# A change to a kernel

A Trainium2 kernel in raw Bass. Each change is traced through the code before it is run; then its result is given, and at the end why.

## The inputs

From the reference program:

~~~python
kernel_name = 'mk_adj_preln_d1_adj_512_c73bf2'
_drawn_inputs = setup_inputs
def setup_inputs(seed: int = 0):
    np.random.seed(seed)
    _w = jnp.asarray
    def _rec_inputs():
        import jax
        import jax.numpy as jnp
        _gk = jax.random.key(seed)
        x = -0.0002928 + 1 * jax.random.normal(jax.random.fold_in(_gk, 1), (16, 1024, 512), jnp.float32)
        _w = (1.0 + jnp.arange(1024, dtype=jnp.float32)) ** -0.5
        _w = _w / _w.mean()
        _pij = jnp.clip(0.0078125 * _w[:, None] * _w[None, :], 0.0, 1.0)
        _a = jax.random.uniform(jax.random.fold_in(_gk, 2), (1024, 1024)) < _pij
        _a = jnp.logical_or(_a, jnp.eye(1024, dtype=bool))
        _af = _a.astype(jnp.float32)
        adj = _af
        return x, adj
    x, adj = _rec_inputs()
    def _L0_gnn_setup():
        import jax, jax.numpy as jnp
        import numpy as np
        B, N, D = (4, 2048, 512)
        H, HD = (8, 64)
        key = jax.random.key(seed)
        ks = jax.random.split(key, 6)
        x = jax.random.normal(ks[0], (B, N, D), dtype=jnp.float32)
        adj = (jax.random.uniform(ks[1], (N, N)) < 0.1).astype(jnp.float32)
        adj = jnp.maximum(adj, jnp.eye(N, dtype=jnp.float32))
        s = 0.02
        Wq = jax.random.normal(ks[2], (D, H * HD), dtype=jnp.float32) * s
        Wk = jax.random.normal(ks[3], (D, H * HD), dtype=jnp.float32) * s
        Wv = jax.random.normal(ks[4], (D, H * HD), dtype=jnp.float32) * s
        bq = jnp.zeros((H * HD,), dtype=jnp.float32)
        bk = jnp.zeros((H * HD,), dtype=jnp.float32)
        bv = jnp.zeros((H * HD,), dtype=jnp.float32)
        return {'x': x, 'adj': adj, 'Wq': Wq, 'bq': bq, 'Wk': Wk, 'bk': bk, 'Wv': Wv, 'bv': bv}
    _L0_gnn_all = _L0_gnn_setup()
    _L0_gnn_in = {k: v for k, v in _L0_gnn_all.items() if k in ('Wq', 'bq', 'Wk', 'bk', 'Wv', 'bv', )}
    del _L0_gnn_all
    return {
        "x": x,
        "adj": adj,
        "L0_gnn_Wq": _L0_gnn_in["Wq"],
        "L0_gnn_bq": _L0_gnn_in["bq"],
        "L0_gnn_Wk": _L0_gnn_in["Wk"],
        "L0_gnn_bk": _L0_gnn_in["bk"],
        "L0_gnn_Wv": _L0_gnn_in["Wv"],
        "L0_gnn_bv": _L0_gnn_in["bv"],
    }
def setup_inputs(seed=0):
    import zlib
    import numpy as np
    out = dict(_drawn_inputs(seed))
    spreads = {'L0_gnn_bq': (0.0, 0.8), 'L0_gnn_bk': (0.0, 0.8), 'L0_gnn_bv': (0.0, 0.1)}
    factors = {'L0_gnn_Wq': 7.476, 'L0_gnn_Wk': 6.99}
    for name, (base, spread) in spreads.items():
        noise = np.random.default_rng([zlib.crc32(name.encode()), seed]).standard_normal(out[name].shape)
        drawn = base * np.exp(spread * noise) if base else spread * noise
        out[name] = jnp.asarray(drawn.astype(out[name].dtype))
    for name, factor in factors.items():
        out[name] = (out[name] * factor).astype(out[name].dtype)
    return out
~~~

## The kernel

This version passes the check below. Parts that the changes do not touch are left out, as marked.

~~~python
from contextlib import ExitStack
import numpy as np
import concourse.bass as bass
from concourse import mybir
F32 = mybir.dt.float32
F32R = mybir.dt.float32r
BF16 = mybir.dt.bfloat16
ALU = mybir.AluOpType
ACT = mybir.ActivationFunctionType
AX = mybir.AxisListType
P = 128
B, N, D, H = 16, 1024, 512, 8
HD = D // H
C = D // P
NB = N // P
PAIRS = H // 2
GROUPS = 2 * H
GB = NB // 2
UNITS = GROUPS * NB
SBLOCKS = H * NB
SCALE = float(HD) ** -0.5
EPS = 1e-5
MASKED = 1.0e9
HALF = N // 2
RING = 8
LEAD = 5
LAG = 2
QK_SLOTS = ((4, 6), (8, 9), (12, 14), (16, 17))
QK_START = {32 * p + s: (p, k) for p in range(PAIRS) for k, (s, _) in enumerate(QK_SLOTS)}
QK_AT = {32 * p + s: (p, k) for p in range(PAIRS) for k, (_, s) in enumerate(QK_SLOTS)}
HT_SLOTS = (83, 84, 86, 88, 92, 94, 96, 103)
HT_AT = {s: t for t, s in enumerate(HT_SLOTS)}
STATS_AT = {s - 4: t for t, s in enumerate(HT_SLOTS)}
V_FROM = UNITS - 6
V_AT = {V_FROM + j: (1, j) for j in range(6)} | {0: (0, 6), 1: (0, 7)}
V_SPLIT_AT = {s + 1: v for s, v in V_AT.items() if s + 1 < UNITS} | {0: (0, 5)}
XLN = 3
XLN_USES = [len(range(r, NB, XLN)) for r in range(XLN)]
def some(n):
    return not (isinstance(n, int) and n <= 0)
def adj_preln_kernel(nc, x, adj, Wq, bq, Wk, bk, Wv, bv, out):
    with ExitStack() as ctx:
        def sb(name, shape, dt=F32):
            return ctx.enter_context(nc.sbuf_tensor(name, shape, dt))
        def sem(name):
            return ctx.enter_context(nc.semaphore(name))
        wqk_dram = nc.dram_tensor("wqk_split", [PAIRS, P, 2 * C * 2 * P], F32, kind="Internal").ap()
        probs = sb("probs", [P, RING, N])
        mask = sb("mask", [P, NB, N], BF16)
        hT = sb("hT", [P, 2, C, N], F32R)
        vs = sb("vs", [P, NB, H, 2 * HD], F32R)
# ... lines 52 to 57 left out
        wv = sb("wv", [P, 2, C, D], F32R)
        wqk = sb("wqk", [P, 2, C, 2, P], F32R)
        pT = sb("pT", [P, 2, 2, GB * P], F32R)
        oT = sb("oT", [P, GB * P])
        xres = sb("xres", [P, 2, NB, P])
        xln = sb("xln", [P, XLN, D])
        proj = sb("proj", [P, HALF])
        vb = sb("vb", [P, D])
        bv_all = sb("bv_all", [P, D])
        bqk = sb("bqk", [P, 2, PAIRS])
        ident = sb("ident", [P, P])
        yparts = sb("yparts", [P, GB, 2, HD])
        y = sb("y", [P, GB, HD])
        negmax = sb("negmax", [P, RING])
        rowsum = sb("rowsum", [P, 2 * RING])
        rinv = sb("rinv", [P, 2, GB])
        bn = sb("bn", [P, XLN, nc.vector.BN_STATS_DIM])
        mv = sb("mv", [P, XLN, 2])
        rstd = sb("rstd", [P, XLN])
        negmean = sb("negmean", [P, XLN])
        minus_half = sb("minus_half", [P, 1])
        stage = probs[:, 0:6, :].rearrange("p a n -> p (a n)").rearrange(
            "p (w c n) -> p w c n", w=3, c=C)
        wqk_stage = vs[:, :, :, :].rearrange("p a h d -> p (a h d)").rearrange(
            "p (r w c l n) -> p r w c l n", r=PAIRS, w=2, c=C, l=2)
        S = ctx.enter_context(nc.psum_tensor("S", [P, 2, N], F32))
        T = ctx.enter_context(nc.psum_tensor("T", [P, 2, GB * P], F32))
        O = ctx.enter_context(nc.psum_tensor("O", [P, GB * P], F32))
        misc = ctx.enter_context(nc.psum_tensor("misc", [P, D], F32))
        w_in, adj_in, b_in = sem("w_in"), sem("adj_in"), sem("b_in")
        wv_split, wqk_split, wqk_stored = sem("wv_split"), sem("wqk_split"), sem("wqk_stored")
        w_hi, w_used = sem("w_hi"), sem("w_used")
        mask_made, mask_zero, consts, ident_zero = sem("mask_made"), sem("mask_zero"), sem("consts"), sem("ident_zero")
        bias_made = sem("bias_made")
        wqk_in = sem("wqk_in")
        xln_in = [sem(f"xln_in{r}") for r in range(XLN)]
        xres_in = [sem(f"xres_in{r}") for r in range(2)]
        stored = [sem(f"stored{r}") for r in range(2)]
        bn_done, mv_done, ln_part, ln_done = sem("bn_done"), sem("mv_done"), sem("ln_part"), sem("ln_done")
        h_turned, h_hi, h_lo = sem("h_turned"), sem("h_hi"), sem("h_lo")
        qk_mm, qk_evac, qk_ready = sem("qk_mm"), sem("qk_evac"), sem("qk_ready")
        qk_high, k_own, k_natural = sem("qk_high"), sem("k_own"), sem("k_natural")
        v_mm, v_biased, v_hi, v_ready = sem("v_mm"), sem("v_biased"), sem("v_hi"), sem("v_ready")
# ... lines 101 to 103 left out
        o_copied, o_turned, y_summed, y_scaled, y_added = (
            sem("o_copied"), sem("o_turned"), sem("y_summed"), sem("y_scaled"), sem("y_added"))
        dve_passed, gp_passed, sp_passed = sem("dve_passed"), sem("gp_passed"), sem("sp_passed")
        block = ctx.enter_context(nc.Block())
        def qk_buffers(pair, second):
            if not second:
                return qA[:, :], k1A[:, :], k2A[:, :]
            r = pair % 2
            return qB[:, r, :], k1B[:, r, :], k2B[:, r, :]
        def before(b, slot, is_y, last):
            uses = []
            for s in range(slot + 1):
                if s in V_AT and not (last and s >= V_FROM):
# ... lines 117 to 120 left out
                    uses.append((s, False, qk_evac, 4 * (PAIRS * b + p + 1) + k + 1))
                if s in HT_AT and not last:
                    uses.append((s, False, h_lo, NB * (b + 1) + HT_AT[s] + 1))
                if s % NB == LAG:
                    uses.append((s, True, y_copied, GROUPS * b + s // NB))
            at = [n for n, use in enumerate(uses) if use[:2] == (slot, is_y)][0]
            if at == 0:
                return v_biased, NB * b + 6
            return uses[at - 1][2:]
        @block.sync
        def _(sp):
            def load_xln(b, t):
                sp.sem_inc(sp_passed)
                sp.dma_start(xln[:, t % XLN, :], x[b, t * P:(t + 1) * P, :]).then_inc(xln_in[t % XLN], 16)
            def load_xres(b, p):
                sp.sem_inc(sp_passed)
                src = x[b].rearrange("(i t) c -> t i c", t=P)[:, :, p * P:(p + 1) * P]
                sp.dma_start(xres[:, p % 2], src).then_inc(xres_in[p % 2], 16)
            def load_wqk(p):
                sp.dma_start(wqk[:].rearrange("p w c l n -> p (w c l n)").bitcast(F32),
                             wqk_dram[p]).then_inc(wqk_in, 16)
            def store(b, p):
                sp.sem_inc(sp_passed)
                dst = out[b].rearrange("(i t) c -> t i c", t=P)[:, :, p * P:(p + 1) * P]
                sp.dma_start(dst, xres[:, p % 2]).then_inc(stored[p % 2], 16)
            for t in range(XLN):
                sp.dma_start(xln[:, t, :], x[0, t * P:(t + 1) * P, :]).then_inc(xln_in[t], 16)
            for w, src in enumerate((Wq, Wk, Wv)):
                sp.dma_start(stage[:, w], src.rearrange("(c p) n -> p c n", p=P)).then_inc(w_in, 16)
            for w, src in enumerate((bq, bk)):
                sp.dma_start(bqk[:, w, :], src.rearrange("(r p) -> p r", p=P),
                             allow_slow_non_contiguous=True).then_inc(b_in, 16)
            sp.dma_start(bv_all[:], bv.partition_broadcast(P)).then_inc(b_in, 16)
            sp.wait_ge(wqk_split, 4)
            sp.dma_start(wqk_dram.rearrange("r p n -> p r n"),
                         wqk_stage.rearrange("p r w c l n -> p r (w c l n)").bitcast(F32)).then_inc(wqk_stored, 16)
            sp.wait_ge(w_used, 1)
            sp.dma_start(probs[:, :, :], adj.rearrange("(i p) n -> p i n", p=P)).then_inc(adj_in, 16)
            sp.wait_ge(wqk_stored, 16)
            load_wqk(0)
            for t in range(XLN, NB):
                sp.wait_ge(h_turned, t - XLN + 1)
                load_xln(0, t)
            for p in range(2):
                load_xres(0, p)
            sp.wait_ge(qk_mm, 4)
            load_wqk(1)
            def body(b, first=False, last=False):
                for p in range(PAIRS):
                    if not (first and p == 0):
# ... lines 171 to 184 left out
                        load_wqk((p + 2) % PAIRS)
                    if last:
                        continue
                    if p == 1:
                        sp.wait_ge(h_turned, NB * (b + 1))
                        for t in range(XLN):
                            load_xln(b + 1, t)
                    if p == 2:
# ... lines 193 to 204 left out
        def _(gp):
            gp.memset(ident[:], 0.0).then_inc(ident_zero, 1)
            gp.memset(minus_half[:], -0.5).then_inc(ident_zero, 1)
            gp.wait_ge(ident_zero, 2)
            gp.affine_select(out=ident[:], in_=ident[:], compare_op=ALU.not_equal, fill=1.0, base=0,
                             pattern=[[-1, P]], channel_multiplier=1).then_inc(consts, 1)
            def normalise(b, t):
                r, n = t % XLN, NB * b + t
                gp.wait_ge(mv_done, n + 1)
                gp.sem_inc(gp_passed)
                gp.tensor_scalar(rstd[:, r:r + 1], mv[:, r, 1:2], EPS, None, ALU.add).then_inc(ln_part, 1)
                gp.tensor_scalar(negmean[:, r:r + 1], mv[:, r, 0:1], -1.0, None, ALU.mult).then_inc(ln_part, 1)
                gp.wait_ge(ln_part, 3 * n + 2)
                gp.tensor_tensor(rstd[:, r:r + 1], rstd[:, r:r + 1], minus_half[:], ALU.pow).then_inc(ln_part, 1)
                gp.wait_ge(ln_part, 3 * n + 3)
                gp.sem_inc(gp_passed)
                gp.tensor_scalar(xln[:, r, :], xln[:, r, :], negmean[:, r:r + 1], rstd[:, r:r + 1],
                                 ALU.add, ALU.mult).then_inc(ln_done, 1)
            def split_v(b, j):
                gp.wait_ge(v_hi, NB * b + j + 1)
                v3 = vs[:, j, :, :].bitcast(F32)
                gp.tensor_tensor(vs[:, j, :, HD:], vb[:].rearrange("p (h d) -> p h d", h=H),
                                 v3[:, :, :HD], ALU.subtract).then_inc(v_ready, 1)
            def k_low(b, p, k):
# ... lines 229 to 231 left out
                for second in range(2):
                    _, k1, k2 = qk_buffers(p, second)
                    rows = slice(HD * second, HD * second + HD)
                    gp.tensor_tensor(k2[rows, cols], proj[rows, :], k1[rows, cols].bitcast(F32),
                                     ALU.subtract).then_inc(k_natural, 1)
                    gp.wait_ge(k_natural, n + 1 + second)
                gp.sem_inc(gp_passed)
            def finish(b, g):
                n, p = GROUPS * b + g, (g // 4) % 2
                if some(n):
                    gp.wait_ge(y_added, n)
                gp.wait_ge(y_copied, n + 1)
                gp.tensor_tensor(y[:], yparts[:, :, 0], yparts[:, :, 1], ALU.add).then_inc(y_summed, 1)
                gp.wait_ge(inverted, n + 1)
                gp.wait_ge(y_summed, n + 1)
                gp.tensor_tensor(y[:], y[:], rinv[:, g % 2, :].unsqueeze(2).to_broadcast([P, GB, HD]),
                                 ALU.mult).then_inc(y_scaled, 1)
                gp.wait_ge(y_scaled, n + 1)
                if g % 4 == 0:
                    gp.wait_ge(xres_in[p], 16 * (2 * b + (g // 8) + 1))
                cols = HD * ((g // 2) % 2)
                dst = xres[:, p, GB * (g % 2):GB * (g % 2) + GB, cols:cols + HD]
                gp.tensor_tensor(dst, dst, y[:], ALU.add).then_inc(y_added, 1)
            for t in range(NB):
                normalise(0, t)
            for k in (0, 2):
                k_low(0, 0, k)
            for j in range(5):
                split_v(0, j)
            def body(b, first=False, last=False):
                for u in range(UNITS):
                    if u in STATS_AT and not last:
                        normalise(b + 1, STATS_AT[u])
                    if u in V_SPLIT_AT and not (last and u > V_FROM):
                        nxt, j = V_SPLIT_AT[u]
                        split_v(b + nxt, j)
                    if u - 1 in QK_AT and QK_AT[u - 1][1] % 2 == 0 and not (
                            last and QK_AT[u - 1][0] == PAIRS - 1):
                        k_low(b, QK_AT[u - 1][0] + 1, QK_AT[u - 1][1])
                    if u % NB == LAG and not (first and u == LAG):
                        if u == LAG:
                            finish(b - 1, GROUPS - 1)
                        else:
                            finish(b, u // NB - 1)
# ... lines 276 to 281 left out
        def _(pe):
            def turn_h(b, t, free=None):
                pe.wait_ge(ln_done, NB * b + t + 1)
                if free:
                    pe.wait_ge(*free)
                for c in range(C):
                    mm = pe.transpose(misc[:, c * P:(c + 1) * P], xln[:, t % XLN, c * P:(c + 1) * P], ident[:])
                mm.then_inc(h_turned, 1)
            def project_qk(b, p, k, part, free=None):
                w, half = 1 - k % 2, k // 2
                pair = PAIRS * b + p
                cols = slice(half * HALF, (half + 1) * HALF)
                if part == 0:
                    pe.wait_ge(h_lo, NB * (b + p // PAIRS) + GB * (half + 1))
                    pe.wait_ge(wqk_in, 16 * (pair + 1))
                    pe.wait_ge(*free)
                parts = [(c, wl, hl) for c in range(C) for wl, hl in ((0, 0), (0, 1), (1, 0))]
                count = len(parts) // 2
                for n in range(part * count, (part + 1) * count):
                    c, wl, hl = parts[n]
                    mm = pe.matmul(misc[:], wqk[:, w, c, wl, :], hT[:, hl, c, cols],
                                   start=n == 0, stop=n == len(parts) - 1)
                if part == 1:
                    mm.then_inc(qk_mm, 1)
            def project_v(b, j, free):
                pe.wait_ge(h_lo, NB * (b + 1))
                pe.wait_ge(*free)
                if isinstance(b, int) and b == 0:
                    pe.wait_ge(wv_split, 1)
                parts = [(c, wl, hl) for c in range(C) for wl, hl in ((0, 0), (1, 0), (0, 1))]
                for n, (c, wl, hl) in enumerate(parts):
                    mm = pe.matmul(misc[:], hT[:, hl, c, j * P:(j + 1) * P], wv[:, wl, c, :],
                                   start=n == 0, stop=n == len(parts) - 1)
                mm.then_inc(v_mm, 1)
# ... lines 316 to 376 left out
            for k in range(4):
                project_qk(0, 0, k, 0, (qk_evac, k) if k else (h_lo, NB))
                project_qk(0, 0, k, 1)
            for s in range(LEAD):
                score(0, s)
            for j in range(6):
                project_v(0, j, (v_biased, j) if j else (qk_evac, 4))
            def body(b, first=False, last=False):
                for u in range(UNITS):
                    if u % NB == LAG:
                        fill(b, u, last)
                        turn_probs(b, u)
                        score_ahead(b, u, last)
                        contract(b, u - LAG)
# ... lines 391 to 410 left out
        def _(act):
# ... lines 412 to 417 left out
            def copy_y(b, g):
                n = GROUPS * b + g
                act.wait_ge(o_turned, n + 1)
                if some(n):
                    act.wait_ge(y_summed, n)
                act.copy(yparts[:].rearrange("p i l d -> p (i l d)"), misc[:]).then_inc(y_copied, 1)
            def probs_hi(b, u):
                n = UNITS * b + u
# ... lines 426 to 438 left out
            def evacuate_qk(b, p, k):
                w, pair = 1 - k % 2, PAIRS * b + p
                act.wait_ge(qk_mm, 4 * pair + k + 1)
                if some(4 * pair + k):
                    act.wait_ge(qk_ready, 4 * pair + k)
                if k % 2:
                    act.wait_ge(k_natural, 4 * pair + k + 1)
                act.activation(proj[:], misc[:], ACT.Identity, bias=bqk[:, w, p % PAIRS:p % PAIRS + 1],
                               scale=-SCALE if w == 0 else 1.0).then_inc(qk_evac, 1)
            def high(b, p, k, second):
                cols = slice(k // 2 * HALF, (k // 2 + 1) * HALF)
                q, k1, _ = qk_buffers(p, second)
                at = HD if second else 0
                if not second:
                    act.wait_ge(qk_evac, 4 * (PAIRS * b + p) + k + 1)
                if k % 2:
                    act.copy(q[at:at + HD, cols], proj[at:at + HD, :]).then_inc(qk_high, 1)
                else:
                    act.copy(k1[HD - at:2 * HD - at, cols], proj[at:at + HD, :]).then_inc(qk_high, 1)
            def h_high(b, t):
                act.wait_ge(h_turned, NB * b + t + 1)
                act.activation(hT[:, 0, :, t * P:(t + 1) * P], misc[:].rearrange("p (c n) -> p c n", c=C),
                               ACT.Relu).then_inc(h_hi, 1)
            def v_high(b, j):
                act.wait_ge(v_biased, NB * b + j + 1)
                used = UNITS * (b - 1) + UNITS - NB + j + 1
                if some(used):
                    act.wait_ge(contracted, used)
                act.copy(vs[:, j, :, :HD], vb[:].rearrange("p (h d) -> p h d", h=H)).then_inc(v_hi, 1)
# ... lines 468 to 471 left out
                evacuate_qk(0, 0, k)
                high(0, 0, k, 0)
                high(0, 0, k, 1)
            for s in range(LEAD - 1):
                exponential(0, s)
            act.wait_ge(wqk_stored, 16)
            for j in range(5):
                v_high(0, j)
            def body(b, first=False, last=False):
                for u in range(UNITS):
                    if u == 1 and not first:
# ... lines 483 to 513 left out
        def _(dve):
            def stats(b, t):
                r, n = t % XLN, NB * b + t
                dve.wait_ge(xln_in[r], 16 * (XLN_USES[r] * b + t // XLN + 1))
                if some(n - XLN + 1):
                    dve.wait_ge(ln_done, n - XLN + 1)
                dve.bn_stats(bn[:, r, :], xln[:, r, :]).then_inc(bn_done, 1)
                dve.wait_ge(bn_done, n + 1)
                dve.sem_inc(dve_passed)
                dve.bn_aggr(mv[:, r, :], bn[:, r, :]).then_inc(mv_done, 1)
            def h_low(b, t):
                dve.wait_ge(h_hi, NB * b + t + 1)
                cols = slice(t * P, (t + 1) * P)
                dve.scalar_tensor_tensor(hT[:, 1, :, cols], misc[:].rearrange("p (c n) -> p c n", c=C), 0.0,
                                         hT[:, 0, :, cols].bitcast(F32), ALU.max, ALU.subtract).then_inc(h_lo, 1)
            def k_high(b, p, k):
# ... lines 530 to 532 left out
                for second in range(2):
                    _, k1, _ = qk_buffers(p, second)
                    rows = slice(HD * second, HD * second + HD)
                    dve.tensor_copy(k1[rows, cols], proj[rows, :]).then_inc(k_own, 1)
            def low_across(b, p, k, second):
                n = 4 * (PAIRS * b + p) + k
                cols = slice(k // 2 * HALF, (k // 2 + 1) * HALF)
                q, k1, k2 = qk_buffers(p, second)
                hi, lo = (q, q) if k % 2 else (k1, k2)
                at = HD if second else 0
                if k % 2:
                    dve.wait_ge(qk_high, 2 * n + 1 + second)
                else:
                    dve.wait_ge(k_own, n + 1 + second)
                    if second:
                        dve.wait_ge(qk_high, 2 * n + 2)
                        dve.wait_ge(k_natural, n + 2)
                done = dve.tensor_tensor(lo[HD - at:2 * HD - at, cols], proj[at:at + HD, :],
                                         hi[at:at + HD, cols].bitcast(F32), ALU.subtract)
                if second:
                    done.then_inc(qk_ready, 1)
            def bias_v(b, j):
                n = NB * b + j
                dve.wait_ge(v_mm, n + 1)
                if some(n):
                    dve.wait_ge(v_ready, n)
                dve.tensor_tensor(vb[:], misc[:], bv_all[:], ALU.add).then_inc(v_biased, 1)
            def shift(b, s):
                n = SBLOCKS * b + s
                dve.wait_ge(scored, n + 1)
                dve.sem_inc(dve_passed)
                dve.tensor_tensor_reduce(S[:, s % 2, :], S[:, s % 2, :], mask[:, s % NB, :], 1.0,
                                         3.0e38, ALU.add, ALU.min,
                                         negmax[:, s % RING:s % RING + 1]).then_inc(shifted, 1)
# ... lines 567 to 570 left out
            def invert(b, g):
                n, r = GROUPS * b + g, g % 2
                if some(n - 1):
                    dve.wait_ge(y_added, n - 1)
                dve.wait_ge(exped, GB * (n + 1))
                at = GB * g % (2 * RING)
                dve.reciprocal(rinv[:, r, :], rowsum[:, at:at + GB]).then_inc(inverted, 1)
            dve.wait_ge(b_in, 48)
            dve.tensor_scalar(bqk[:, 0, :], bqk[:, 0, :], -SCALE, None, ALU.mult).then_inc(bias_made, 1)
            dve.wait_ge(w_in, 48)
            for w in range(2):
                src = stage[:, w].rearrange("p c (r n) -> p c r n", r=PAIRS)
                for r in range(PAIRS):
                    hi = dve.tensor_copy(wqk_stage[:, r, w, :, 0, :], src[:, :, r, :])
                hi.then_inc(w_hi, 1)
            dve.tensor_copy(wv[:, 0], stage[:, 2]).then_inc(w_hi, 1)
            dve.wait_ge(w_hi, 3)
            for w in range(2):
                src = stage[:, w].rearrange("p c (r n) -> p c r n", r=PAIRS)
                for r in range(PAIRS):
                    lo = dve.tensor_tensor(wqk_stage[:, r, w, :, 1, :], src[:, :, r, :],
                                           wqk_stage[:, r, w, :, 0, :].bitcast(F32), ALU.subtract)
                lo.then_inc(wqk_split, 2)
            dve.tensor_tensor(wv[:, 1], stage[:, 2], wv[:, 0].bitcast(F32), ALU.subtract).then_inc(wv_split, 1)
            dve.wait_ge(wv_split, 1)
            dve.sem_inc(w_used, 1)
            for t in range(NB):
                stats(0, t)
                if t >= 1:
                    h_low(0, t - 1)
            h_low(0, NB - 1)
            dve.wait_ge(adj_in, 16)
            for i in range(NB):
                last = dve.tensor_scalar(mask[:, i, :], probs[:, i, :], 0.0, MASKED, ALU.is_equal, ALU.mult)
            last.then_inc(mask_made, 1)
            dve.wait_ge(mask_made, 1)
            for k in range(4):
                if k % 2 == 0:
                    k_high(0, 0, k)
                low_across(0, 0, k, 0)
                low_across(0, 0, k, 1)
            for s in range(LEAD):
                shift(0, s)
            for j in range(6):
                bias_v(0, j)
            def body(b, first=False, last=False):
                for u in range(UNITS):
                    if u == LAG and not first:
                        invert(b - 1, GROUPS - 1)
                    if u > LAG and u % NB == LAG:
                        invert(b, u // NB - 1)
                    v_now = u in V_AT and not (last and u >= V_FROM)
                    if v_now and u % NB == LAG:
                        bias_v(b + V_AT[u][0], V_AT[u][1])
                    probs_low(b, u)
                    s = u // 2 + LEAD
                    if u % 2 == 0 and s < SBLOCKS:
                        shift(b, s)
                    if u % 2 == 0 and s >= SBLOCKS and not last:
                        shift(b + 1, s - SBLOCKS)
                    if v_now and u % NB != LAG:
                        bias_v(b + V_AT[u][0], V_AT[u][1])
                    for ago in range(1, 4):
                        if u - ago in QK_AT and not (last and QK_AT[u - ago][0] == PAIRS - 1):
                            p, k = QK_AT[u - ago]
                            if ago == 1 and k % 2 == 0:
                                k_high(b, p + 1, k)
                            second = ago - 1 if k % 2 else ago - 2
                            if second in (0, 1):
                                low_across(b, p + 1, k, second)
                    if u - 1 in HT_AT and not last:
                        h_low(b + 1, HT_AT[u - 1])
                    if u in STATS_AT and not last:
                        stats(b + 1, STATS_AT[u])
            body(0, first=True)
# ... lines 646 to 649 left out
_INS = ["x", "adj", "L0_gnn_Wq", "L0_gnn_bq", "L0_gnn_Wk", "L0_gnn_bk", "L0_gnn_Wv", "L0_gnn_bv"]
def kernel(**inputs):
# ... lines 652 to 655 left out
    for name in _INS:
        a = np.ascontiguousarray(inputs[name])
        arrays[f"in_{name}"] = a
        args.append(nc.dram_tensor(f"in_{name}", a.shape, mybir.dt.from_np(a.dtype), kind="ExternalInput").ap())
    args.append(nc.dram_tensor("out_0", (B, N, D), F32, kind="ExternalOutput").ap())
# ... lines 661 to 664 left out
~~~

## The check

Each version is built for the chip and then run in the instruction-level simulator with its race detector on. The run must end, and the outputs must be finite and agree with the reference within bounds. A version can fail by a data race, a semaphore race, a deadlock, NaN or inf, wrong values, a read of memory that it has not written, or a refusal by the build. The simulator fills memory that was never written with NaN and refuses most reads of bytes that still belong to an earlier tile.

## Change 1, to the kernel above

~~~diff
--- before.py
+++ after.py
@@ -28,12 +28,14 @@
 QK_SLOTS = ((4, 6), (8, 9), (12, 14), (16, 17))
 QK_START = {32 * p + s: (p, k) for p in range(PAIRS) for k, (s, _) in enumerate(QK_SLOTS)}
 QK_AT = {32 * p + s: (p, k) for p in range(PAIRS) for k, (_, s) in enumerate(QK_SLOTS)}
-HT_SLOTS = (83, 84, 86, 88, 92, 94, 96, 103)
+HT_SLOTS = (83, 85, 87, 89, 91, 93, 95, 97)
 HT_AT = {s: t for t, s in enumerate(HT_SLOTS)}
-STATS_AT = {s - 4: t for t, s in enumerate(HT_SLOTS)}
-V_FROM = UNITS - 6
-V_AT = {V_FROM + j: (1, j) for j in range(6)} | {0: (0, 6), 1: (0, 7)}
-V_SPLIT_AT = {s + 1: v for s, v in V_AT.items() if s + 1 < UNITS} | {0: (0, 5)}
+NORM_AT = {s - 3: t for t, s in enumerate(HT_SLOTS)}
+STATS_AT = {(22 if t < GB else 54) + 4 * (t % GB): t for t in range(NB)}
+V_FROM = UNITS - 5
+V_EARLY = UNITS - V_FROM
+V_AT = {V_FROM + j: (1, j) for j in range(V_EARLY)} | {0: (0, 5), 1: (0, 6), 3: (0, 7)}
+V_SPLIT_AT = {s + 1: v for s, v in V_AT.items() if s + 1 < UNITS} | {0: (0, V_EARLY - 1)}
 XLN = 3
 XLN_USES = [len(range(r, NB, XLN)) for r in range(XLN)]
 def some(n):
@@ -61,32 +63,35 @@
         oT = sb("oT", [P, GB * P])
         xres = sb("xres", [P, 2, NB, P])
         xln = sb("xln", [P, XLN, D])
-        proj = sb("proj", [P, HALF])
+        proj = sb("proj", [P, 2, HALF])
         vb = sb("vb", [P, D])
         bv_all = sb("bv_all", [P, D])
         bqk = sb("bqk", [P, 2, PAIRS])
         ident = sb("ident", [P, P])
         yparts = sb("yparts", [P, GB, 2, HD])
-        y = sb("y", [P, GB, HD])
         negmax = sb("negmax", [P, RING])
         rowsum = sb("rowsum", [P, 2 * RING])
         rinv = sb("rinv", [P, 2, GB])
         bn = sb("bn", [P, XLN, nc.vector.BN_STATS_DIM])
-        mv = sb("mv", [P, XLN, 2])
-        rstd = sb("rstd", [P, XLN])
-        negmean = sb("negmean", [P, XLN])
+        mv = sb("mv", [P, NB, 2])
+        rstd = sb("rstd", [P, NB])
+        negmean = sb("negmean", [P, NB])
         minus_half = sb("minus_half", [P, 1])
         stage = probs[:, 0:6, :].rearrange("p a n -> p (a n)").rearrange(
             "p (w c n) -> p w c n", w=3, c=C)
-        wqk_stage = vs[:, :, :, :].rearrange("p a h d -> p (a h d)").rearrange(
-            "p (r w c l n) -> p r w c l n", r=PAIRS, w=2, c=C, l=2)
+        wqk_stage = vs[:, 0:6, :, :].rearrange("p a h d -> p (a h d)").rearrange(
+            "p (r w c l n) -> p r w c l n", r=PAIRS - 1, w=2, c=C, l=2)
+        x0 = [probs[:, 6:8, :].rearrange("p a (t n) -> p (a t) n", n=D),
+              xres[:, :, :, :].rearrange("p a i c -> p (a i c)").rearrange("p (t n) -> p t n", n=D)]
         S = ctx.enter_context(nc.psum_tensor("S", [P, 2, N], F32))
         T = ctx.enter_context(nc.psum_tensor("T", [P, 2, GB * P], F32))
         O = ctx.enter_context(nc.psum_tensor("O", [P, GB * P], F32))
         misc = ctx.enter_context(nc.psum_tensor("misc", [P, D], F32))
-        w_in, adj_in, b_in = sem("w_in"), sem("adj_in"), sem("b_in")
+        w_in, adj_in = [sem(f"w_in{w}") for w in range(3)], [sem(f"adj_in{i}") for i in range(4)]
+        x0_in, b_in = [sem(f"x0_in{i}") for i in range(2)], sem("b_in")
         wv_split, wqk_split, wqk_stored = sem("wv_split"), sem("wqk_split"), sem("wqk_stored")
-        w_hi, w_used = sem("w_hi"), sem("w_used")
+        w0_split = sem("w0_split")
+        w_hi = sem("w_hi")
         mask_made, mask_zero, consts, ident_zero = sem("mask_made"), sem("mask_zero"), sem("consts"), sem("ident_zero")
         bias_made = sem("bias_made")
         wqk_in = sem("wqk_in")
@@ -110,6 +115,8 @@
                 return qA[:, :], k1A[:, :], k2A[:, :]
             r = pair % 2
             return qB[:, r, :], k1B[:, r, :], k2B[:, r, :]
+        def x_tile(b, t):
+            return xln[:, t % XLN, :] if some(b) else x0[t // GB][:, t % GB, :]
         def before(b, slot, is_y, last):
             uses = []
             for s in range(slot + 1):
@@ -121,11 +128,11 @@
                     uses.append((s, False, qk_evac, 4 * (PAIRS * b + p + 1) + k + 1))
                 if s in HT_AT and not last:
                     uses.append((s, False, h_lo, NB * (b + 1) + HT_AT[s] + 1))
-                if s % NB == LAG:
+                if s % NB == LAG and some(GROUPS * b + s // NB):
                     uses.append((s, True, y_copied, GROUPS * b + s // NB))
             at = [n for n, use in enumerate(uses) if use[:2] == (slot, is_y)][0]
             if at == 0:
-                return v_biased, NB * b + 6
+                return v_biased, NB * b + V_EARLY
             return uses[at - 1][2:]
         @block.sync
         def _(sp):
@@ -143,27 +150,35 @@
                 sp.sem_inc(sp_passed)
                 dst = out[b].rearrange("(i t) c -> t i c", t=P)[:, :, p * P:(p + 1) * P]
                 sp.dma_start(dst, xres[:, p % 2]).then_inc(stored[p % 2], 16)
-            for t in range(XLN):
-                sp.dma_start(xln[:, t, :], x[0, t * P:(t + 1) * P, :]).then_inc(xln_in[t], 16)
-            for w, src in enumerate((Wq, Wk, Wv)):
-                sp.dma_start(stage[:, w], src.rearrange("(c p) n -> p c n", p=P)).then_inc(w_in, 16)
+            for i in range(2):
+                src = x[0, i * HALF:(i + 1) * HALF].rearrange("(t p) n -> p t n", p=P)
+                sp.dma_start(x0[i], src).then_inc(x0_in[i], 16)
+            for w, src in ((1, Wk), (0, Wq), (2, Wv)):
+                sp.dma_start(stage[:, w], src.rearrange("(c p) n -> p c n", p=P)).then_inc(w_in[w], 16)
             for w, src in enumerate((bq, bk)):
                 sp.dma_start(bqk[:, w, :], src.rearrange("(r p) -> p r", p=P),
                              allow_slow_non_contiguous=True).then_inc(b_in, 16)
             sp.dma_start(bv_all[:], bv.partition_broadcast(P)).then_inc(b_in, 16)
-            sp.wait_ge(wqk_split, 4)
-            sp.dma_start(wqk_dram.rearrange("r p n -> p r n"),
-                         wqk_stage.rearrange("p r w c l n -> p r (w c l n)").bitcast(F32)).then_inc(wqk_stored, 16)
-            sp.wait_ge(w_used, 1)
-            sp.dma_start(probs[:, :, :], adj.rearrange("(i p) n -> p i n", p=P)).then_inc(adj_in, 16)
-            sp.wait_ge(wqk_stored, 16)
-            load_wqk(0)
-            for t in range(XLN, NB):
-                sp.wait_ge(h_turned, t - XLN + 1)
-                load_xln(0, t)
+            adj_blocks = adj.rearrange("(i p) n -> p i n", p=P)
+            def load_adj(i):
+                sp.dma_start(probs[:, 2 * i:2 * i + 2, :], adj_blocks[:, 2 * i:2 * i + 2]).then_inc(adj_in[i], 16)
+            sp.wait_ge(h_turned, GB)
+            load_adj(3)
+            sp.wait_ge(wqk_split, 2)
+            load_adj(0)
+            load_adj(1)
+            sp.dma_start(wqk_dram[0], wqk[:].rearrange("p w c l n -> p (w c l n)").bitcast(F32)
+                         ).then_inc(wqk_stored, 16)
+            sp.dma_start(wqk_dram[1:].rearrange("r p n -> p r n"),
+                         wqk_stage.rearrange("p r w c l n -> p r (w c l n)").bitcast(F32)
+                         ).then_inc(wqk_stored, 16)
+            sp.wait_ge(wv_split, 1)
+            load_adj(2)
+            sp.wait_ge(h_turned, NB)
             for p in range(2):
                 load_xres(0, p)
             sp.wait_ge(qk_mm, 4)
+            sp.wait_ge(wqk_stored, 32)
             load_wqk(1)
             def body(b, first=False, last=False):
                 for p in range(PAIRS):
@@ -185,8 +200,15 @@
                         load_wqk((p + 2) % PAIRS)
                     if last:
                         continue
+                    if p < 2:
+                        for t in range(p * GB, (p + 1) * GB):
+                            if t < XLN:
+                                sp.wait_ge(h_turned, NB * (b + 1))
+                            else:
+                                sp.wait_ge(bn_done, NB * (b + 1) + t - XLN + 1)
+                            load_xln(b + 1, t)
                     if p == 1:
-                        sp.wait_ge(h_turned, NB * (b + 1))
+                        sp.wait_ge(bn_done, NB * (b + 2))
                         for t in range(XLN):
                             load_xln(b + 1, t)
                     if p == 2:
@@ -208,17 +230,22 @@
             gp.wait_ge(ident_zero, 2)
             gp.affine_select(out=ident[:], in_=ident[:], compare_op=ALU.not_equal, fill=1.0, base=0,
                              pattern=[[-1, P]], channel_multiplier=1).then_inc(consts, 1)
-            def normalise(b, t):
-                r, n = t % XLN, NB * b + t
+            def spread(b, t):
+                n = NB * b + t
                 gp.wait_ge(mv_done, n + 1)
                 gp.sem_inc(gp_passed)
-                gp.tensor_scalar(rstd[:, r:r + 1], mv[:, r, 1:2], EPS, None, ALU.add).then_inc(ln_part, 1)
-                gp.tensor_scalar(negmean[:, r:r + 1], mv[:, r, 0:1], -1.0, None, ALU.mult).then_inc(ln_part, 1)
+                gp.tensor_scalar(rstd[:, t:t + 1], mv[:, t, 1:2], EPS, None, ALU.add).then_inc(ln_part, 1)
+                gp.tensor_scalar(negmean[:, t:t + 1], mv[:, t, 0:1], -1.0, None, ALU.mult).then_inc(ln_part, 1)
                 gp.wait_ge(ln_part, 3 * n + 2)
-                gp.tensor_tensor(rstd[:, r:r + 1], rstd[:, r:r + 1], minus_half[:], ALU.pow).then_inc(ln_part, 1)
-                gp.wait_ge(ln_part, 3 * n + 3)
+                gp.tensor_tensor(rstd[:, t:t + 1], rstd[:, t:t + 1], minus_half[:], ALU.pow).then_inc(ln_part, 1)
+            def normalise(b, t):
+                r = t % XLN
+                if some(b):
+                    gp.wait_ge(xln_in[r], 16 * (XLN_USES[r] * (2 * b - 1) + t // XLN + 1))
+                gp.wait_ge(ln_part, 3 * (NB * b + t + 1))
                 gp.sem_inc(gp_passed)
-                gp.tensor_scalar(xln[:, r, :], xln[:, r, :], negmean[:, r:r + 1], rstd[:, r:r + 1],
+                tile = x_tile(b, t)
+                gp.tensor_scalar(tile, tile, negmean[:, t:t + 1], rstd[:, t:t + 1],
                                  ALU.add, ALU.mult).then_inc(ln_done, 1)
             def split_v(b, j):
                 gp.wait_ge(v_hi, NB * b + j + 1)
@@ -232,36 +259,39 @@
                 for second in range(2):
                     _, k1, k2 = qk_buffers(p, second)
                     rows = slice(HD * second, HD * second + HD)
-                    gp.tensor_tensor(k2[rows, cols], proj[rows, :], k1[rows, cols].bitcast(F32),
+                    gp.tensor_tensor(k2[rows, cols], proj[rows, k % 2, :], k1[rows, cols].bitcast(F32),
                                      ALU.subtract).then_inc(k_natural, 1)
                     gp.wait_ge(k_natural, n + 1 + second)
                 gp.sem_inc(gp_passed)
             def finish(b, g):
                 n, p = GROUPS * b + g, (g // 4) % 2
-                if some(n):
-                    gp.wait_ge(y_added, n)
+                y = yparts[:, :, 0]
                 gp.wait_ge(y_copied, n + 1)
-                gp.tensor_tensor(y[:], yparts[:, :, 0], yparts[:, :, 1], ALU.add).then_inc(y_summed, 1)
+                gp.tensor_tensor(y, y, yparts[:, :, 1], ALU.add).then_inc(y_summed, 1)
                 gp.wait_ge(inverted, n + 1)
                 gp.wait_ge(y_summed, n + 1)
-                gp.tensor_tensor(y[:], y[:], rinv[:, g % 2, :].unsqueeze(2).to_broadcast([P, GB, HD]),
+                gp.tensor_tensor(y, y, rinv[:, g % 2, :].unsqueeze(2).to_broadcast([P, GB, HD]),
                                  ALU.mult).then_inc(y_scaled, 1)
                 gp.wait_ge(y_scaled, n + 1)
                 if g % 4 == 0:
                     gp.wait_ge(xres_in[p], 16 * (2 * b + (g // 8) + 1))
                 cols = HD * ((g // 2) % 2)
                 dst = xres[:, p, GB * (g % 2):GB * (g % 2) + GB, cols:cols + HD]
-                gp.tensor_tensor(dst, dst, y[:], ALU.add).then_inc(y_added, 1)
+                gp.tensor_tensor(dst, dst, y, ALU.add).then_inc(y_added, 1)
+            for t in range(NB):
+                spread(0, t)
             for t in range(NB):
                 normalise(0, t)
             for k in (0, 2):
                 k_low(0, 0, k)
-            for j in range(5):
+            for j in range(V_EARLY - 1):
                 split_v(0, j)
             def body(b, first=False, last=False):
                 for u in range(UNITS):
                     if u in STATS_AT and not last:
-                        normalise(b + 1, STATS_AT[u])
+                        spread(b + 1, STATS_AT[u])
+                    if u in NORM_AT and not last:
+                        normalise(b + 1, NORM_AT[u])
                     if u in V_SPLIT_AT and not (last and u > V_FROM):
                         nxt, j = V_SPLIT_AT[u]
                         split_v(b + nxt, j)
@@ -285,7 +315,7 @@
                 if free:
                     pe.wait_ge(*free)
                 for c in range(C):
-                    mm = pe.transpose(misc[:, c * P:(c + 1) * P], xln[:, t % XLN, c * P:(c + 1) * P], ident[:])
+                    mm = pe.transpose(misc[:, c * P:(c + 1) * P], x_tile(b, t)[:, c * P:(c + 1) * P], ident[:])
                 mm.then_inc(h_turned, 1)
             def project_qk(b, p, k, part, free=None):
                 w, half = 1 - k % 2, k // 2
@@ -293,7 +323,10 @@
                 cols = slice(half * HALF, (half + 1) * HALF)
                 if part == 0:
                     pe.wait_ge(h_lo, NB * (b + p // PAIRS) + GB * (half + 1))
-                    pe.wait_ge(wqk_in, 16 * (pair + 1))
+                    if some(pair):
+                        pe.wait_ge(wqk_in, 16 * pair)
+                    else:
+                        pe.wait_ge(w0_split, 2)
                     pe.wait_ge(*free)
                 parts = [(c, wl, hl) for c in range(C) for wl, hl in ((0, 0), (0, 1), (1, 0))]
                 count = len(parts) // 2
@@ -377,14 +410,13 @@
             for k in range(4):
                 project_qk(0, 0, k, 0, (qk_evac, k) if k else (h_lo, NB))
                 project_qk(0, 0, k, 1)
+            for j in range(V_EARLY):
+                project_v(0, j, (v_biased, j) if j else (qk_evac, 4))
             for s in range(LEAD):
                 score(0, s)
-            for j in range(6):
-                project_v(0, j, (v_biased, j) if j else (qk_evac, 4))
             def body(b, first=False, last=False):
                 for u in range(UNITS):
                     if u % NB == LAG:
-                        fill(b, u, last)
                         turn_probs(b, u)
                         score_ahead(b, u, last)
                         contract(b, u - LAG)
@@ -419,7 +451,7 @@
                 n = GROUPS * b + g
                 act.wait_ge(o_turned, n + 1)
                 if some(n):
-                    act.wait_ge(y_summed, n)
+                    act.wait_ge(y_added, n)
                 act.copy(yparts[:].rearrange("p i l d -> p (i l d)"), misc[:]).then_inc(y_copied, 1)
             def probs_hi(b, u):
                 n = UNITS * b + u
@@ -439,11 +471,9 @@
             def evacuate_qk(b, p, k):
                 w, pair = 1 - k % 2, PAIRS * b + p
                 act.wait_ge(qk_mm, 4 * pair + k + 1)
-                if some(4 * pair + k):
-                    act.wait_ge(qk_ready, 4 * pair + k)
-                if k % 2:
-                    act.wait_ge(k_natural, 4 * pair + k + 1)
-                act.activation(proj[:], misc[:], ACT.Identity, bias=bqk[:, w, p % PAIRS:p % PAIRS + 1],
+                if some(4 * pair + k - 1):
+                    act.wait_ge(qk_ready, 4 * pair + k - 1)
+                act.activation(proj[:, k % 2], misc[:], ACT.Identity, bias=bqk[:, w, p % PAIRS:p % PAIRS + 1],
                                scale=-SCALE if w == 0 else 1.0).then_inc(qk_evac, 1)
             def high(b, p, k, second):
                 cols = slice(k // 2 * HALF, (k // 2 + 1) * HALF)
@@ -452,9 +482,9 @@
                 if not second:
                     act.wait_ge(qk_evac, 4 * (PAIRS * b + p) + k + 1)
                 if k % 2:
-                    act.copy(q[at:at + HD, cols], proj[at:at + HD, :]).then_inc(qk_high, 1)
+                    act.copy(q[at:at + HD, cols], proj[at:at + HD, k % 2, :]).then_inc(qk_high, 1)
                 else:
-                    act.copy(k1[HD - at:2 * HD - at, cols], proj[at:at + HD, :]).then_inc(qk_high, 1)
+                    act.copy(k1[HD - at:2 * HD - at, cols], proj[at:at + HD, k % 2, :]).then_inc(qk_high, 1)
             def h_high(b, t):
                 act.wait_ge(h_turned, NB * b + t + 1)
                 act.activation(hT[:, 0, :, t * P:(t + 1) * P], misc[:].rearrange("p (c n) -> p c n", c=C),
@@ -472,11 +502,11 @@
                 evacuate_qk(0, 0, k)
                 high(0, 0, k, 0)
                 high(0, 0, k, 1)
+            act.wait_ge(wqk_stored, 32)
+            for j in range(V_EARLY - 1):
+                v_high(0, j)
             for s in range(LEAD - 1):
                 exponential(0, s)
-            act.wait_ge(wqk_stored, 16)
-            for j in range(5):
-                v_high(0, j)
             def body(b, first=False, last=False):
                 for u in range(UNITS):
                     if u == 1 and not first:
@@ -514,13 +544,14 @@
         def _(dve):
             def stats(b, t):
                 r, n = t % XLN, NB * b + t
-                dve.wait_ge(xln_in[r], 16 * (XLN_USES[r] * b + t // XLN + 1))
-                if some(n - XLN + 1):
-                    dve.wait_ge(ln_done, n - XLN + 1)
-                dve.bn_stats(bn[:, r, :], xln[:, r, :]).then_inc(bn_done, 1)
+                if some(b):
+                    dve.wait_ge(xln_in[r], 16 * (XLN_USES[r] * 2 * (b - 1) + t // XLN + 1))
+                else:
+                    dve.wait_ge(x0_in[t // GB], 16)
+                dve.bn_stats(bn[:, r, :], x_tile(b, t)).then_inc(bn_done, 1)
                 dve.wait_ge(bn_done, n + 1)
                 dve.sem_inc(dve_passed)
-                dve.bn_aggr(mv[:, r, :], bn[:, r, :]).then_inc(mv_done, 1)
+                dve.bn_aggr(mv[:, t, :], bn[:, r, :]).then_inc(mv_done, 1)
             def h_low(b, t):
                 dve.wait_ge(h_hi, NB * b + t + 1)
                 cols = slice(t * P, (t + 1) * P)
@@ -533,7 +564,7 @@
                 for second in range(2):
                     _, k1, _ = qk_buffers(p, second)
                     rows = slice(HD * second, HD * second + HD)
-                    dve.tensor_copy(k1[rows, cols], proj[rows, :]).then_inc(k_own, 1)
+                    dve.tensor_copy(k1[rows, cols], proj[rows, k % 2, :]).then_inc(k_own, 1)
             def low_across(b, p, k, second):
                 n = 4 * (PAIRS * b + p) + k
                 cols = slice(k // 2 * HALF, (k // 2 + 1) * HALF)
@@ -547,7 +578,7 @@
                     if second:
                         dve.wait_ge(qk_high, 2 * n + 2)
                         dve.wait_ge(k_natural, n + 2)
-                done = dve.tensor_tensor(lo[HD - at:2 * HD - at, cols], proj[at:at + HD, :],
+                done = dve.tensor_tensor(lo[HD - at:2 * HD - at, cols], proj[at:at + HD, k % 2, :],
                                          hi[at:at + HD, cols].bitcast(F32), ALU.subtract)
                 if second:
                     done.then_inc(qk_ready, 1)
@@ -577,58 +608,59 @@
                 dve.reciprocal(rinv[:, r, :], rowsum[:, at:at + GB]).then_inc(inverted, 1)
             dve.wait_ge(b_in, 48)
             dve.tensor_scalar(bqk[:, 0, :], bqk[:, 0, :], -SCALE, None, ALU.mult).then_inc(bias_made, 1)
-            dve.wait_ge(w_in, 48)
-            for w in range(2):
-                src = stage[:, w].rearrange("p c (r n) -> p c r n", r=PAIRS)
-                for r in range(PAIRS):
-                    hi = dve.tensor_copy(wqk_stage[:, r, w, :, 0, :], src[:, :, r, :])
-                hi.then_inc(w_hi, 1)
-            dve.tensor_copy(wv[:, 0], stage[:, 2]).then_inc(w_hi, 1)
-            dve.wait_ge(w_hi, 3)
-            for w in range(2):
-                src = stage[:, w].rearrange("p c (r n) -> p c r n", r=PAIRS)
-                for r in range(PAIRS):
-                    lo = dve.tensor_tensor(wqk_stage[:, r, w, :, 1, :], src[:, :, r, :],
-                                           wqk_stage[:, r, w, :, 0, :].bitcast(F32), ALU.subtract)
-                lo.then_inc(wqk_split, 2)
-            dve.tensor_tensor(wv[:, 1], stage[:, 2], wv[:, 0].bitcast(F32), ALU.subtract).then_inc(wv_split, 1)
-            dve.wait_ge(wv_split, 1)
-            dve.sem_inc(w_used, 1)
             for t in range(NB):
                 stats(0, t)
-                if t >= 1:
-                    h_low(0, t - 1)
-            h_low(0, NB - 1)
-            dve.wait_ge(adj_in, 16)
-            for i in range(NB):
-                last = dve.tensor_scalar(mask[:, i, :], probs[:, i, :], 0.0, MASKED, ALU.is_equal, ALU.mult)
-            last.then_inc(mask_made, 1)
-            dve.wait_ge(mask_made, 1)
+            def split_w(w, r):
+                src = stage[:, w, :, r * P:(r + 1) * P]
+                parts = wqk[:, w] if r == 0 else wqk_stage[:, r - 1, w]
+                dve.tensor_copy(parts[:, :, 0, :], src).then_inc(w_hi, 1)
+                return src, parts
+            for rs in ((0,), range(1, PAIRS)):
+                for w in (1, 0):
+                    if 0 in rs:
+                        dve.wait_ge(w_in[w], 16)
+                    for r in rs:
+                        src, parts = split_w(w, r)
+                        dve.wait_ge(w_hi, 1 + (1 - w) + r * 2 if r == 0 else 2 + (1 - w) * (PAIRS - 1) + r)
+                        lo = dve.tensor_tensor(parts[:, :, 1, :], src, parts[:, :, 0, :].bitcast(F32),
+                                               ALU.subtract)
+                    lo.then_inc(w0_split if 0 in rs else wqk_split, 1)
+                if 0 in rs:
+                    for t in range(NB):
+                        h_low(0, t)
+            dve.wait_ge(w_in[2], 16)
+            dve.tensor_copy(wv[:, 0], stage[:, 2]).then_inc(w_hi, 1)
+            dve.wait_ge(w_hi, 2 * PAIRS + 1)
+            dve.tensor_tensor(wv[:, 1], stage[:, 2], wv[:, 0].bitcast(F32), ALU.subtract).then_inc(wv_split, 1)
             for k in range(4):
                 if k % 2 == 0:
                     k_high(0, 0, k)
                 low_across(0, 0, k, 0)
                 low_across(0, 0, k, 1)
+            for j in range(V_EARLY):
+                bias_v(0, j)
+            for i in (3, 0, 1, 2):
+                dve.wait_ge(adj_in[i], 16)
+                dve.tensor_scalar(mask[:, 2 * i:2 * i + 2, :], probs[:, 2 * i:2 * i + 2, :], 0.0, MASKED,
+                                  ALU.is_equal, ALU.mult).then_inc(mask_made, 1)
+            dve.wait_ge(mask_made, 4)
             for s in range(LEAD):
                 shift(0, s)
-            for j in range(6):
-                bias_v(0, j)
             def body(b, first=False, last=False):
                 for u in range(UNITS):
                     if u == LAG and not first:
                         invert(b - 1, GROUPS - 1)
                     if u > LAG and u % NB == LAG:
                         invert(b, u // NB - 1)
-                    v_now = u in V_AT and not (last and u >= V_FROM)
-                    if v_now and u % NB == LAG:
-                        bias_v(b + V_AT[u][0], V_AT[u][1])
                     probs_low(b, u)
+                    if u - 1 in HT_AT and not last:
+                        h_low(b + 1, HT_AT[u - 1])
                     s = u // 2 + LEAD
                     if u % 2 == 0 and s < SBLOCKS:
                         shift(b, s)
                     if u % 2 == 0 and s >= SBLOCKS and not last:
                         shift(b + 1, s - SBLOCKS)
-                    if v_now and u % NB != LAG:
+                    if u in V_AT and not (last and u >= V_FROM):
                         bias_v(b + V_AT[u][0], V_AT[u][1])
                     for ago in range(1, 4):
                         if u - ago in QK_AT and not (last and QK_AT[u - ago][0] == PAIRS - 1):
@@ -638,8 +670,6 @@
                             second = ago - 1 if k % 2 else ago - 2
                             if second in (0, 1):
                                 low_across(b, p + 1, k, second)
-                    if u - 1 in HT_AT and not last:
-                        h_low(b + 1, HT_AT[u - 1])
                     if u in STATS_AT and not last:
                         stats(b + 1, STATS_AT[u])
             body(0, first=True)
~~~

### Trace

1. Hunks in order.
- Tables: new `HT_SLOTS`, `NORM_AT`, `STATS_AT`, `V_FROM`=123, `V_EARLY`=5, `V_AT`.
- SBUF: `proj` doubled, `y` dropped, `mv`/`rstd`/`negmean` 8 columns; `wqk_stage` shrunk to `vs[:, 0:6]`; `x0` aliases `probs[6:8]` and `xres`; semaphores split.
- `x_tile` and `before` altered.
- SP: start loads, four adjacency loads, two `wqk_stored` DMAs, two passes of `xln` loads.
- GP: `spread` apart from `normalise`; `finish` in place in `yparts`.
- PE: `wqk_in` threshold, `w0_split`, V before scores, one `fill` removed.
- ACT: `copy_y`, `evacuate_qk`, V order.
- DVE: `stats`, weight split, masks, body order.

2. Space. Bytes per partition: probs 32768, mask 16384, hT 32768, vs 32768, wv 16384, wqk 8192, pT 8192, oT 2048, xres 8192, xln 6144, proj 4096, vb and bv_all 4096, bqk 32, ident 512, yparts 2048: 174624. The q/k buffers are declared in omitted lines; their uses suggest three of 4096 and three of 8192, giving 211488. Small tiles add about 332: 211820 against about 208 KiB. It fits on that reading, with little slack.

3. Do the start aliases collide? `stage` w=0,1,2 covers probs rows 0-1, 2-3, 4-5; `x0[0]` covers rows 6-7, four tiles of 512. `load_adj(3)` waits `h_turned` 4, after the transposes of tiles 0-3, which follow `normalise` and `stats`. `load_adj(0)` and `(1)` wait `wqk_split` 2, after the last subtract of both stages. `load_adj(2)` waits `wv_split`. `load_xres` waits `h_turned` 8. Each overwrite has its reader's count.

4. Weight split counts. r=0 waits 1 (w=1) and 2 (w=0). Then w=1, r=1..3 waits 3, 4, 5; w=0 waits 6, 7, 8; V waits 9. Each equals the copies issued. `wqk_stage` needs 3·2·4·2·128=6144 floats, exactly six vs blocks. Pair 0 lives in `wqk`, is stored to `wqk_dram[0]`, and `load_wqk(1)` waits `wqk_stored` 32, both DMAs complete. ACT's `v_high` also waits 32 before touching vs. Pair 1's first load gives `wqk_in` 16, matching `16 * pair`.

5. Can the start deadlock? DVE runs stats, w0 split, h_low, splits, k/q lows, `bias_v`, then masks. `bias_v(0,1)` needs `v_ready` 1, hence `v_high(0,0)`, hence `wqk_stored` 32, hence `wqk_split` 2, earlier on DVE. `bias_v(0,4)` needs `v_ready` 4; GP and ACT handle j=0..3 before their bodies. PE does V before scores, so nothing in front needs a mask. The chain runs forward. Shifts wait `mask_made` 4.

6. `bn` reuse: in batch 0, stats(3) overwrites `bn[:,0]` without the old `ln_done` wait. The reader was `bn_aggr(0)` on DVE itself. The Trainium skill calls the Vector queue strict FIFO. `wait_ge(bn_done, 2)` and `3` sit between, each behind bn_aggr(0). This is a write after a read, ordered by these waits; the read-after-write keeps its `bn_done` wait. Ordered.

7. `xln_in` counts. USES are 3, 3, 2, and each batch from 1 loads each slot twice. Batch 1, t=0: stats waits 16; normalise, r=0, waits 16·(3+1)=64. Batch 1, t=7 (r=1): stats 48, normalise 96. Batch 2, t=0: stats 16·(6+1)=112. These follow the loads printed for the first pass and t<3 of the second; the remaining second-pass loads are under `if p == 2`, in omitted lines. Reload of t=3 waits `bn_done` +1, t=7 waits +5; the second pass waits all 8. No two loads of a slot are outstanding together.

8. Does SP hold up a consumer? At p=0 it loads t=0..3 before stats at u=22..34. At p=1, t=4..7 feed stats at 54..66, then second-pass tiles 0..2 feed normalise at 80, 82, 84. Stats overwriting `mv[:,t]` is behind `h_turned` of the whole previous batch, carried by the load. No cycle in printed lines.

9. GP spread: `ln_part` waits 3n+2, then pow makes 3n+3 with no immediate wait. The Trainium skill warns that Pool cores are not mutually ordered by program order. Next spread waits 3n+5, only reachable when pow(n) also landed; the last pow is covered by normalise(7) waiting 24. The read of `rstd` is safe.

10. `proj`: k writes half k%2, last read for k-2. `qk_ready` ≥ 4·pair+k-1 means low_across(k-2, second) finished; for even k it had waited `qk_high` 2n+2, `k_own`, `k_natural` n+2, and for odd k `qk_high` 2n+2. All DVE, ACT and GP readers are included; k=2 waits 1. The dropped `k_natural` wait is redundant with two halves.

11. `yparts` in place: GP reads and writes `yparts[:,:,0]`, with `y_summed` and `y_scaled` waits between. ACT refills only after `y_added` n, the last read. finish(g-1) precedes copy_y(g) by eight slots and needs copy_y(g-1), invert(g-1) and, when g-1 is a multiple of 4, `xres_in`, so likely no loop forms.

12. The misc bank. Uses near the change: V 0, 1; y 2; V 3; QK 4-6; QK 8-9; y 10; and later QK 80-81, y 82, HT 83, 85, 87, 89, y 90, HT 91..97, y 98, QK 100. No HT or V falls inside an open QK group, and none has u%8==2, so the `fill` removed at LAG has nothing to do. In batch 0, slot 3 formerly would see `y_copied` 0, no protection; the `some` filter makes slot 1's `v_biased` its predecessor. The first-batch y call is guarded in omitted lines.

13. V timing: splits at 124..127 for j=0..3, then 0, 1, 2, 4 for j=4..7. v_high(b+1,0) waits contracted 128b+121, contract of unit 120, issued at u=122. Unit 7 is contracted at u=9, after slot 4. hT for the next batch is first turned at 83, after projection ends at 81, and V reads at 0, 1, 3 are long past.

14. Weighing: no fault follows from printed lines. The riskiest new access is the second `xln` load under normalise, closed by the `xln_in` threshold with `bn_done`, its t≥3 part resting on omitted SP lines; narrow SBUF slack is next. The forecast is that the version passes.

Verdict before the run: it passes the check (chance of passing: 84 in 100).

### Result

The version passed the check.

## Why change 1 passed

A near version failed with a data race:

~~~text
PsumBankConflict: PSUM bank conflict (core 0): DVE READ(misc) and the earlier PE WRITE(misc) both use PSUM bank 7, partitions 0-31, and nothing orders them: the earlier instruction is PE instruction #217 and engine DVE is only synchronized with PE instructions through #196.
Prior Instruction I-1644 :  PE Matmult out=[dt.float32@misc_set:[[512, 128], [1, 512]]] in=[dt.float32r@wv_set+2560:[[4096, 128], [1, 512]], dt.float32r@hT_set+1920:[[8192, 128], [1, 128]]] start_tensor_calc=False stop_tensor_calc=False tile_size=(128, 128) tile_position=(0, 0) 
[cut]
~~~

From that version to this one:

~~~diff
--- before.py
+++ after.py
@@ -32,5 +32,5 @@
 HT_AT = {s: t for t, s in enumerate(HT_SLOTS)}
 NORM_AT = {s - 3: t for t, s in enumerate(HT_SLOTS)}
-STATS_AT = {10 * t + 3: t for t in range(NB)}
+STATS_AT = {(22 if t < GB else 54) + 4 * (t % GB): t for t in range(NB)}
 V_FROM = UNITS - 5
 V_EARLY = UNITS - V_FROM
@@ -129,5 +129,5 @@
                 if s in HT_AT and not last:
                     uses.append((s, False, h_lo, NB * (b + 1) + HT_AT[s] + 1))
-                if s % NB == LAG:
+                if s % NB == LAG and some(GROUPS * b + s // NB):
                     uses.append((s, True, y_copied, GROUPS * b + s // NB))
             at = [n for n, use in enumerate(uses) if use[:2] == (slot, is_y)][0]
~~~

The easiest break is reuse of the single `misc` bank by the new V projection at slot 3. `V_AT` now places V tile 6 at slot 1 and tile 7 at slot 3, with the y use at slot 2 between them. In batch 0 that y use does not exist: its recorded condition is `y_copied` at 0, always true. `and some(GROUPS * b + s // NB)` drops this entry, so `before` gives slot 3 the condition of slot 1, a real `v_biased` count.

The near version lacked the filter. Its message shows a PE write with `hT_set+1920` = 1·1024 + 7·128 and `wv_set+2560` = 2048 + 512, which is `project_v` with j=7, c=1. The DVE read is likely `bias_v(0, 6)`; the message does not name it. That version also had `STATS_AT` at `10 * t + 3`, which touches no `misc` use.

The old kernel had the same zero entry, but V sat at slots 0 and 1, and the next `misc` user was QK at slot 4. Likely the DVE's in-order work on later units protected it, through PE waits in lines left out.

Rule: two engines touching one PSUM bank and quadrant must be ordered. The message and the Trainium skill's PSUM page both state it.

On a chip. No chip run of this version is shown, and a pass in the simulator leaves that open.

The trace in hindsight. The forecast was right. Step 12 decided it: "slot 3 formerly would see y_copied 0, no protection", with the `some` filter restoring the `v_biased` condition. The last step ranked the `xln` loads riskiest instead, though the near version failed on `misc`.

Step 7 is false where it says "each batch from 1 loads each slot twice": both passes together load the three slots 6, 6 and 4 times, as 2 × `XLN_USES`. Its thresholds 16, 64, 48, 96 and 112 recount correctly.

Step 2 guessed the q/k buffer sizes; the pass settles that the space fits. Steps 7, 8 and 12 leaned on left-out lines for the later second-pass loads and the first-batch y guard; the pass settles these for the simulator.

To carry over. When a new use of a shared PSUM bank is placed after a use that is absent in the first batch, check that its computed predecessor carries a nonzero wait on the last real reader of that bank.
